# A change to a kernel

A Trainium2 kernel in raw Bass. Each change is traced through the code before it is run; then its result is given, and at the end why.

## The inputs

The reference program's inputs, by name, type and shape:

~~~text
x: float32 [128, 128, 256]
ctx_1024: float32 [128, 128, 256]
mask_1x1xSxS2_ik0: int32 [1, 1, 128, 128]
g_xattn: float32 [1]
g_ffn: float32 [1]
L0_xattn_Wv: float32 [256, 256]
L0_xattn_bv: float32 [256]
L0_xattn_Wk: float32 [256, 256]
L0_xattn_bk: float32 [256]
L0_xattn_Wq: float32 [256, 256]
L0_xattn_bq: float32 [256]
L0_xattn_Wo: float32 [256, 256]
L0_xattn_bo: float32 [256]
L0_ffn_weight: float32 [256, 256]
L0_ffn_aux_weight1: float32 [256, 256]
L0_ffn_aux_weight2: float32 [256, 256]
L0_ffn_bias: float32 [256]
~~~

## The kernel

This version passes the check below. Parts that the changes do not touch are left out, as marked.

~~~python
from contextlib import ExitStack
# ... lines 2 to 7 stand in the diff
ALU = mybir.AluOpType
AX = mybir.AxisListType
P = 128
E = 256
KT = E // P
H = 16
D = E // H
HT = P // D
G = 4
GROUPS = H // G
PAIR = 2
TOK = PAIR * P
UNITS = PAIR * GROUPS
SLOT = 32
# ... lines 22 to 24 left out
def gated_xattn_block(nc, x, ctx, mask, g_xattn, g_ffn, Wv, bv, Wk, bk, Wq, bq, Wo, bo,
                      W1, W2, W3, b_ffn, out):
    N = x.shape[0]
    NP = N // PAIR
    BODY = 4
# ... lines 30 to 32 left out
    with ExitStack() as stack:
        def sb(name, shape, dt=F32):
            return stack.enter_context(nc.sbuf_tensor(name, shape, dt))
        def psum(name, shape):
            return stack.enter_context(nc.psum_tensor(name, shape, F32))
        def sem(name):
            return stack.enter_context(nc.semaphore(name))
        ident = sb("ident", [P, P])
# ... lines 41 to 56 stand in the diff
        gates = sb("gates", [P, 2])
        tgates = sb("tgates", [P, 2])
# ... lines 59 to 73 stand in the diff
        stat6 = sb("stat6", [P, 2, PAIR, 6])
        stat2 = sb("stat2", [P, 2, PAIR, 2])
        ln_t = sb("ln_t", [P, 2, 6, PAIR])
        row_max = [sb(f"row_max{i}", [P, G]) for i in range(2)]
        shifted = [sb(f"shifted{i}", [P, G, P]) for i in range(2)]
        probs = [sb(f"probs{i}", [P, G, P]) for i in range(2)]
        pT = [sb(f"pT{i}", [P, G, P]) for i in range(2)]
# ... lines 81 to 91 stand in the diff
        setup_act = sem("setup_act")
        setup_dve = sem("setup_dve")
        x_landed = [sem(f"x_landed{i}") for i in range(BODY)]
        ctx_landed = [sem(f"ctx_landed{i}") for i in range(2)]
        blocks_landed = [sem(f"blocks_landed{i}") for i in range(2)]
        out_stored = [sem(f"out_stored{i}") for i in range(2)]
# ... lines 98 to 109 stand in the diff
                self.quot, self.rem = quot + rem // BODY if rem // BODY else quot, rem % BODY
                self.n = self.quot * BODY + self.rem if self.rem else self.quot * BODY
                self.known = isinstance(self.n, int)
            def times(self, per, plus):
                return self.quot * (BODY * per) + (self.rem * per + plus)
            def lap(self, ring, per):
                return self.quot * (BODY // ring * per) + (self.rem // ring + 1) * per
            def back(self, k):
                return Pair(self.quot, self.rem - k)
            def exists(self):
                return not self.known or 0 <= self.n < NP
        def turns(eng, body, first=0):
            for t in range(BODY):
                body(Pair(0, t))
            with eng.Fori(1, NP // BODY) as i:
                for r in range(BODY):
                    body(Pair(i, r))
            for t in range(NP, NP + 2):
                body(Pair(t // BODY, t % BODY))
        def wait(eng, semaphore, value):
            if not isinstance(value, int) or value > 0:
# ... lines 131 to 171 stand in the diff
                body(Pair(0, t))
            with sp.Fori(1, NP // BODY - 1) as i:
                for r in range(BODY):
                    body(Pair(i, r))
            for t in range(NP - BODY, NP + 2):
                body(Pair(t // BODY, t % BODY))
            for o in out_stored:
                sp.wait_ge(o, 16 * (NP // 2))
        @block.gpsimd
        def _(pool):
            nc.gpsimd.memset(ident[:], 0.0).then_inc(consts_ready, 1)
# ... lines 183 to 195 stand in the diff
                mean, var = stat2[:, which, :, 0], stat2[:, which, :, 1]
                done = [0]
                def step(out, in0, in1, op):
                    nc.gpsimd.tensor_tensor(out, in0, in1, op).then_inc(pool_step, 1)
                    done[0] += 1
                    pool.wait_ge(pool_step, before + done[0])
                step(vp, var, c_eps[:], ALU.add)
                step(r, vp, c_minus_half[:], ALU.pow)
                for _ in range(NEWTON):
                    step(a, r, r, ALU.mult)
                    step(b, a, vp, ALU.mult)
                    step(a, b, c_minus_half[:], ALU.mult)
                    step(b, a, c_three_halves[:], ALU.add)
                    step(r, r, b, ALU.mult)
                step(a, mean, r, ALU.mult)
                step(nm, c_zero[:], a, ALU.subtract)
                pool.sem_inc(ln_constants, 1)
                assert done[0] == per_ln
            per_ln = 2 + 5 * NEWTON + 2
            def normalise(which, dst, src, ready):
                for b in range(PAIR):
                    last = nc.gpsimd.tensor_scalar(dst[:, b, :], src[:, b, :], ln_t[:, which, 1, b:b + 1],
                                                   ln_t[:, which, 4, b:b + 1], ALU.mult, ALU.add)
# ... lines 219 to 241 stand in the diff
                    nc.gpsimd.tensor_tensor(tg[:], th[:].rearrange("p b e -> p (b e)"), tgates[:, 1:2].to_broadcast([P, PAIR * E]),
                                            ALU.mult).then_inc(pool_step, 1)
                    pool.wait_ge(pool_step, before_2 + STEPS_C)
                    wait(pool, out_stored[c.rem % 2], c.lap(2, 16) - 16)
                    nc.gpsimd.tensor_tensor(res[c.rem % 2][:].rearrange("p b e -> p (b e)"), tg[:],
# ... lines 247 to 273 stand in the diff
                for k in range(KT):
# ... lines 275 to 298 stand in the diff
                            last = nc.tensor.transpose(ps_m[0][:, j * E + k * P:j * E + (k + 1) * P], w[:, k, j * P:(j + 1) * P], ident[:])
                    last.then_inc(setup_pe, 1)
                def product(rhs):
                    for m in range(KT):
                        for k in range(KT):
                            last = nc.tensor.matmul(ps_m[1][:, m * E:(m + 1) * E], wT_s[:, k, m * P:(m + 1) * P], rhs[:, k, :],
                                                    start=(k == 0), stop=(k == KT - 1))
                    last.then_inc(setup_pe, 1)
                transpose_w(w2_s)
                pe.wait_ge(setup_dve, 2)
                product(w3_s)
                pe.wait_ge(setup_dve, 3)
                transpose_w(w1_s)
                pe.wait_ge(setup_dve, 4)
                product(w23_s)
                pe.wait_ge(setup_dve, 5)
                o = ps_m[0][0:1, 0:E]
                nc.tensor.matmul(o, ones_row[0:1, 0:1], bo_raw[:], start=True, stop=False)
# ... lines 317 to 335 stand in the diff
                for h in range(G):
                    last = nc.tensor.transpose(ps_pT[u % 2][:, h, :], probs[u % 2][:, h, :], ident[:])
                last.then_inc(pT_done, 1)
            def weigh_values(b, u):
                n, g = u // GROUPS, u % GROUPS
# ... lines 341 to 350 stand in the diff
                dst = bank_of(f"u{n}", c.back(-2))
                pe.wait_ge(uT_ready, c.times(PAIR, n + 1))
                for g in range(GROUPS):
                    last = nc.tensor.transpose(dst[:, g * P:(g + 1) * P], uT[n][:, g, :], ident[:])
                last.then_inc(u_done, 1)
            def body(t):
                b, c = t.back(1), t.back(2)
                A, B, C = t.exists(), b.exists(), c.exists()
                def attend(u):
                    if B:
                        transpose_probs(b, u)
                    if u > 0 and B:
                        weigh_values(b, u - 1)
                    if u == 0 and C:
                        weigh_values(c, UNITS - 1)
# ... lines 366 to 426 stand in the diff
        @block.scalar
        def _(act):
            act.wait_ge(weights_landed, 16 * 15)
            nc.scalar.activation(tgates[:], gates[:], ACT.Tanh).then_inc(setup_act, 1)
            def flat(a):
# ... lines 432 to 437 stand in the diff
                nc.scalar.activation(flat(probs[u % 2]), flat(shifted[u % 2]), ACT.Exp,
                                     scale=float(D) ** -0.5).then_inc(probs_ready, 1)
            def copy_pT(b, u):
                act.wait_ge(pT_done, b.times(UNITS, u + 1))
                wait(act, pv_done, b.times(UNITS, u - 1))
                copy(flat(pT[u % 2]), flat(ps_pT[u % 2]), pT_ready)
# ... lines 444 to 507 stand in the diff
            dve.wait_ge(weights_landed, 16 * 15)
# ... lines 509 to 531 stand in the diff
                    dve.wait_ge(dve_step, before + done[0])
                def soften(u, stats=None):
                    if stats is not None:
                        which, src, ready = stats
                        for i in range(PAIR):
                            last = nc.vector.bn_stats(stat6[:, which, i, :], src[:, i, :])
                        last.then_inc(dve_step, 1)
                        done[0] += 1
                        if not B:
                            dve.wait_ge(dve_step, before + done[0])
                    if B:
                        maximum(u)
                    if stats is not None:
                        for i in range(PAIR):
                            last = nc.vector.bn_aggr(stat2[:, which, i, :], stat6[:, which, i, :])
                        last.then_inc(ready, 1)
                def maximum(u):
                    dve.wait_ge(s_done, b.times(UNITS, u + 1))
                    step(nc.vector.tensor_reduce(row_max[u % 2][:], ps_s[u % 2][:], axis=AX.X, op=ALU.max))
                    wait(dve, probs_ready, b.times(UNITS, u - 1))
                    nc.vector.tensor_tensor(shifted[u % 2][:], ps_s[u % 2][:], row_max[u % 2][:].unsqueeze(2).to_broadcast([P, G, P]),
                                            ALU.subtract).then_inc(shifted_ready, 1)
                def normalise(n):
# ... lines 555 to 584 stand in the diff
        "L0_ffn_aux_weight1", "L0_ffn_aux_weight2", "L0_ffn_bias"]
def kernel(**inputs):
    import numpy as np
    import concourse.bacc as bacc
# ... lines 589 to 600 left out
~~~

## The check

Each version is built for the chip and then run in the instruction-level simulator with its race detector on. The run must end, and the outputs must be finite and agree with the reference within bounds. A version can fail by a data race, a semaphore race, a deadlock, NaN or inf, wrong values, a read of memory that it has not written, or a refusal by the build. The simulator fills memory that was never written with NaN and refuses most reads of bytes that still belong to an earlier tile.

## Change 1, to the kernel above

~~~diff
--- before.py
+++ after.py
@@ -2,6 +2,7 @@
 import concourse.bass as bass
 from concourse import mybir
 F32 = mybir.dt.float32
+F32R = mybir.dt.float32r
 BF16 = mybir.dt.bfloat16
 I32 = mybir.dt.int32
 ACT = mybir.ActivationFunctionType
@@ -41,16 +42,20 @@
         ident_h = sb("ident_h", [P, P], BF16)
         mask_i = sb("mask_i", [P, P], I32)
         mask_bias = sb("mask_bias", [P, G, P], BF16)
-        wq_s, wk_s, wv_s = (sb(n, [P, KT, E]) for n in ("wq_s", "wk_s", "wv_s"))
+        wq_raw, wk_raw, wv_raw = (sb(n, [P, KT, E]) for n in ("wq_raw", "wk_raw", "wv_raw"))
+        wq_s, wk_s, wv_s, wo_s, wf_s = (sb(n, [P, 2, KT, E], F32R) for n in ("wq_s", "wk_s", "wv_s", "wo_s", "wf_s"))
         wo_raw, w1_s, w2_s, w3_s = (sb(n, [P, KT, E]) for n in ("wo_raw", "w1_s", "w2_s", "w3_s"))
-        wo_s = sb("wo_s", [P, KT, E])
+        wo_g = sb("wo_g", [P, KT, E])
         wT_s = sb("wT_s", [P, KT, E])
         w23_s = sb("w23_s", [P, KT, E])
-        wf_s = sb("wf_s", [P, KT, E])
+        w123_s = sb("w123_s", [P, KT, E])
         bq_s, bk_s, bv_s = (sb(n, [P, KT]) for n in ("bq_s", "bk_s", "bv_s"))
         bo_raw = sb("bo_raw", [1, E])
-        bo_s = sb("bo_s", [1, E])
-        bf_s = sb("bf_s", [1, E])
+        bo_g = sb("bo_g", [1, E])
+        bf_raw = sb("bf_raw", [1, E])
+        bias_low = sb("bias_low", [1, 2, E], F32R)
+        bias_rows = [sb(f"bias_rows{i}", [P, E], F32R) for i in range(2)]
+        ones_sq = sb("ones_sq", [P, P], F32R)
         c_zero, c_eps, c_minus_half, c_three_halves = (sb(n, [P, PAIR]) for n in (
             "c_zero", "c_eps", "c_minus_half", "c_three_halves"))
         ones_row = sb("ones_row", [1, P])
@@ -59,15 +64,15 @@
         x_in = [sb(f"x_in{i}", [P, PAIR, E]) for i in range(BODY)]
         ctx_in = [sb(f"ctx_in{i}", [P, PAIR, E]) for i in range(2)]
         xn = sb("xn", [P, PAIR, E])
-        xT = sb("xT", [P, KT, TOK])
-        cT = sb("cT", [P, KT, TOK])
-        qT = [sb(f"qT{i}", [P, KT, TOK]) for i in range(2)]
-        kT = sb("kT", [P, KT, TOK])
-        k_blocks = [sb(f"k_blocks{i}", [P, KT, HT, TOK]) for i in range(2)]
+        xT = sb("xT", [P, 2, KT, TOK], F32R)
+        cT = sb("cT", [P, 2, KT, TOK], F32R)
+        qT = [sb(f"qT{i}", [P, 2, KT, TOK], F32R) for i in range(2)]
+        kT = sb("kT", [P, 2, KT, TOK], F32R)
+        k_blocks = [sb(f"k_blocks{i}", [P, 2 * KT, HT, TOK], F32R) for i in range(2)]
         v_ones = [sb(f"v_ones{i}", [P, PAIR, H, SLOT]) for i in range(2)]
         y = [sb(f"y{i}", [P, PAIR, E]) for i in range(2)]
         yn = sb("yn", [P, PAIR, E])
-        yT = sb("yT", [P, KT, TOK])
+        yT = sb("yT", [P, 2, KT, TOK], F32R)
         th = sb("th", [P, PAIR, E])
         tg = sb("tg", [P, PAIR * E])
         res = [sb(f"res{i}", [P, PAIR, E]) for i in range(2)]
@@ -81,11 +86,13 @@
         uT = [sb(f"uT{i}", [P, GROUPS, P]) for i in range(2)]
         den_r = [sb(f"den_r{i}", [P, H]) for i in range(2)]
         attn = [sb(f"attn{i}", [P, H, D]) for i in range(2)]
-        aT = sb("aT", [P, KT, TOK])
+        aT = sb("aT", [P, 2, KT, TOK], F32R)
         ps_s = [psum(f"ps_s{i}", [P, G, P]) for i in range(2)]
         ps_pT = [psum(f"ps_pT{i}", [P, G, P]) for i in range(2)]
-        ps_uT = [psum(f"ps_uT{i}", [P, GROUPS, P]) for i in range(2)]
-        ps_m = [psum(f"ps_m{i}", [P, 512]) for i in range(2)]
+        ps_uT = psum("ps_uT", [P, GROUPS, P])
+        ps_m = [psum(f"ps_m{i}", [P, 512]) for i in range(3)]
+        STEPS = ("u0", "xT", "u1", "cT", "aT", "k", "o", "q", "v", "yT", "f")
+        BANK = {name: i % len(ps_m) for i, name in enumerate(STEPS)}
         weights_landed = sem("weights_landed")
         consts_ready = sem("consts_ready")
         setup_pe = sem("setup_pe")
@@ -98,12 +105,15 @@
         (stat1_ready, xn_ready, xT_done, xT_ready, cT_done, cT_ready, k_done, k_ready, q_done, q_ready,
          v_done, v_ready, s_done, shifted_ready, probs_ready, pT_done, pT_ready, pv_done, uT_ready,
          u_done, attn_ready, aT_done, aT_ready, o_done, y_ready, stat2_ready, yn_ready, yT_done, yT_ready,
-         f_done, th_ready, res_ready, dve_step, pool_step, ln_constants) = (sem(n) for n in (
+         f_done, th_ready, res_ready, dve_step, pool_step, ln_constants,
+         xT_high, cT_high, k_high, q_high, aT_high, yT_high, bias_landed) = (sem(n) for n in (
              "stat1_ready", "xn_ready", "xT_done", "xT_ready", "cT_done", "cT_ready", "k_done", "k_ready",
              "q_done", "q_ready", "v_done", "v_ready", "s_done", "shifted_ready", "probs_ready", "pT_done",
              "pT_ready", "pv_done", "uT_ready", "u_done", "attn_ready", "aT_done", "aT_ready", "o_done",
              "y_ready", "stat2_ready", "yn_ready", "yT_done", "yT_ready", "f_done", "th_ready", "res_ready",
-             "dve_step", "pool_step", "ln_constants"))
+             "dve_step", "pool_step", "ln_constants", "xT_high", "cT_high", "k_high", "q_high", "aT_high", "yT_high",
+             "bias_landed"))
+        BIAS_SPLIT, WEIGHTS_SPLIT = 9, 10
         block = stack.enter_context(nc.Block())
         class Pair:
             def __init__(self, quot, rem):
@@ -131,41 +141,49 @@
                 eng.wait_ge(semaphore, value)
         @block.sync
         def _(sp):
-            for dst, src in ((wq_s, Wq), (wk_s, Wk), (wv_s, Wv), (wo_raw, Wo), (w1_s, W1), (w2_s, W2), (w3_s, W3)):
+            for dst, src in ((wq_raw, Wq), (wk_raw, Wk), (wv_raw, Wv), (wo_raw, Wo), (w1_s, W1), (w2_s, W2), (w3_s, W3)):
                 sp.dma_start(dst[:], src.rearrange("(k p) n -> p k n", p=P)).then_inc(weights_landed, 16)
             for dst, src in ((bq_s, bq), (bk_s, bk), (bv_s, bv)):
                 sp.dma_start(dst[:], src.rearrange("(k p) -> p k", p=P), allow_slow_non_contiguous=True).then_inc(weights_landed, 16)
-            for dst, src in ((bo_raw, bo), (bf_s, b_ffn)):
+            for dst, src in ((bo_raw, bo), (bf_raw, b_ffn)):
                 sp.dma_start(dst[:], src.rearrange("(a n) -> a n", a=1)).then_inc(weights_landed, 16)
             for j, src in enumerate((g_xattn, g_ffn)):
                 sp.dma_start(gates[:, j:j + 1], src.rearrange("(a n) -> a n", a=1).to_broadcast([P, 1])).then_inc(weights_landed, 16)
             sp.dma_start(mask_i[:], mask[0, 0]).then_inc(weights_landed, 16)
             def early(value, most):
                 return value if isinstance(value, int) else sp.snap(value, min_val=0, max_val=most)
-            def load(p):
+            def load_x(p):
                 n = early(p.n, NP - 1)
-                x_free, ctx_free = early(p.times(1, -3), NP), early(p.times(1, -1), NP)
-                wait(sp, y_ready, x_free)
+                wait(sp, y_ready, p.times(1, -3))
                 sp.dma_start(x_in[p.rem][:], x_v[:, bass.ds(n, 1)].rearrange("s p b e -> s (p b) e")).then_inc(x_landed[p.rem], 16)
-                wait(sp, cT_done, ctx_free)
+            def load_ctx(p):
+                n = early(p.n, NP - 1)
+                wait(sp, cT_done, p.times(1, -1))
                 sp.dma_start(ctx_in[p.rem % 2][:], ctx_v[:, bass.ds(n, 1)].rearrange("s p b e -> s (p b) e")).then_inc(ctx_landed[p.rem % 2], 16)
             def spread(p):
                 sp.wait_ge(k_ready, p.times(1, 1))
-                for m in range(KT):
-                    for h in range(HT):
-                        sp.dma_start(k_blocks[p.rem % 2][h * D:(h + 1) * D, m, h, :],
-                                     kT[h * D:(h + 1) * D, m, :]).then_inc(blocks_landed[p.rem % 2], 16)
+                for h in range(HT):
+                    rows = slice(h * D, (h + 1) * D)
+                    sp.dma_start(k_blocks[p.rem % 2][rows, :, h, :].bitcast(F32),
+                                 kT[rows, :, :, :].rearrange("d a m n -> d (a m) n").bitcast(F32)).then_inc(blocks_landed[p.rem % 2], 16)
             def store(p):
                 n, written = early(p.n, NP - 1), early(p.times(1, 1), NP)
                 sp.wait_ge(res_ready, written)
                 sp.dma_start(out_v[:, bass.ds(n, 1)].rearrange("s p b e -> s (p b) e"), res[p.rem % 2][:]).then_inc(out_stored[p.rem % 2], 16)
+            sp.wait_ge(setup_dve, BIAS_SPLIT)
+            for i in range(2):
+                sp.dma_start(bias_rows[i][1:2, :].bitcast(F32), bias_low[0:1, i, :].bitcast(F32)).then_inc(bias_landed, 16)
             def body(t):
                 if t.known and t.n == 0:
-                    load(t)
+                    load_ctx(t)
+                    load_x(t)
+                    load_x(t.back(-1))
                 if t.back(-1).exists():
-                    load(t.back(-1))
+                    load_ctx(t.back(-1))
                 if t.exists():
                     spread(t)
+                if t.back(-2).exists():
+                    load_x(t.back(-2))
                 if t.back(2).exists():
                     store(t.back(2))
             for t in range(BODY):
@@ -183,13 +201,16 @@
             nc.gpsimd.memset(ident_h[:], 0.0).then_inc(consts_ready, 1)
             for tile, value in ((c_zero, 0.0), (c_eps, EPS), (c_minus_half, -0.5), (c_three_halves, 1.5)):
                 nc.gpsimd.memset(tile[:], value)
-            nc.gpsimd.memset(ones_row[:], 1.0).then_inc(consts_ready, 1)
-            pool.wait_ge(consts_ready, 3)
+            nc.gpsimd.memset(ones_row[:], 1.0)
+            nc.gpsimd.memset(ones_sq[:].bitcast(F32), 1.0)
+            for i in range(2):
+                nc.gpsimd.memset(bias_rows[i][:].bitcast(F32), 0.0).then_inc(consts_ready, 1)
+            pool.wait_ge(consts_ready, 4)
             for m in (ident, ident_h):
                 nc.gpsimd.affine_select(out=m[:], in_=m[:], compare_op=ALU.not_equal, fill=1.0, base=0,
                                         pattern=[[-1, P]], channel_multiplier=1).then_inc(consts_ready, 1)
             for i in range(2):
-                nc.gpsimd.memset(k_blocks[i][:].rearrange("p a b c -> p (a b c)"), 0.0).then_inc(consts_ready, 1)
+                nc.gpsimd.memset(k_blocks[i][:].rearrange("p a b c -> p (a b c)").bitcast(F32), 0.0).then_inc(consts_ready, 1)
                 nc.gpsimd.memset(v_ones[i][:].rearrange("p a b c -> p (a b c)"), 1.0).then_inc(consts_ready, 1)
             def rstd(which, before):
                 vp, r, a, b, nm = (ln_t[:, which, j, :] for j in range(5))
@@ -219,23 +240,28 @@
                     last.then_inc(ready, 1)
             STEPS_A, STEPS_C = per_ln, per_ln + 1
             def body(t):
-                c = t.back(2)
+                nxt, c = t.back(-1), t.back(2)
                 if t.known:
-                    before_1 = STEPS_A * min(t.n, NP) + STEPS_C * max(0, t.n - 2)
-                    before_2 = before_1 + (STEPS_A if t.exists() else 0)
+                    before_1 = STEPS_A * min(t.n + (t.n > 0), NP) + STEPS_C * max(0, t.n - 2)
+                    before_2 = STEPS_A * min(t.n + 2, NP) + STEPS_C * max(0, t.n - 2)
                 else:
-                    before_1 = t.times(STEPS_A + STEPS_C, -2 * STEPS_C)
-                    before_2 = t.times(STEPS_A + STEPS_C, STEPS_A - 2 * STEPS_C)
-                if t.exists():
-                    pool.wait_ge(stat1_ready, t.times(1, 1))
-                    wait(pool, xT_done, t.times(1, 0))
-                    pool.wait_ge(x_landed[t.rem], t.lap(BODY, 16))
-                    rstd(0, before_1)
-                    normalise(0, xn, x_in[t.rem], xn_ready)
+                    before_1 = t.times(STEPS_A + STEPS_C, STEPS_A - 2 * STEPS_C)
+                    before_2 = t.times(STEPS_A + STEPS_C, 2 * STEPS_A - 2 * STEPS_C)
+                def norm_1(p, before):
+                    wait(pool, xT_done, p.times(1, 0))
+                    pool.wait_ge(x_landed[p.rem], p.lap(BODY, 16))
+                    pool.wait_ge(stat1_ready, p.times(1, 1))
+                    rstd(0, before)
+                    normalise(0, xn, x_in[p.rem], xn_ready)
+                if t.known and t.n == 0:
+                    norm_1(t, 0)
+                    before_1 = STEPS_A
+                if nxt.exists():
+                    norm_1(nxt, before_1)
                 if c.exists():
-                    pool.wait_ge(stat2_ready, c.times(1, 1))
                     wait(pool, yT_done, c.times(1, 0))
                     pool.wait_ge(y_ready, c.times(1, 1))
+                    pool.wait_ge(stat2_ready, c.times(1, 1))
                     rstd(1, before_2)
                     normalise(1, yn, y[c.rem % 2], yn_ready)
                     pool.wait_ge(th_ready, c.times(1, 1))
@@ -247,27 +273,22 @@
                                             y[c.rem % 2][:].rearrange("p b e -> p (b e)"), ALU.add).then_inc(res_ready, 1)
             pool.wait_ge(setup_act, 1)
             turns(pool, body)
-        MISC = [("u0", 0), ("xT", 1), ("u1", 0), ("cT", 1), ("aT", 0), ("k", 1), ("o", 0), ("q", 1), ("v", 0), ("yT", 1), ("f", 0)]
         @block.tensor
         def _(pe):
-            read_by = {"u0": (attn_ready, 2, 1, 2), "u1": (attn_ready, 2, 2, 2), "xT": (xT_ready, 1, 1, 0), "cT": (cT_ready, 1, 1, 0),
-                       "aT": (aT_ready, 1, 1, 2), "k": (k_ready, 2, 2, 0), "o": (y_ready, 1, 1, 2), "q": (q_ready, 2, 2, 0),
-                       "v": (v_ready, 1, 1, 0), "yT": (yT_ready, 1, 1, 2), "f": (th_ready, 1, 1, 2)}
-            read_by["k"] = (k_ready, 1, 1, 0)
-            read_by["q"] = (q_ready, 1, 1, 0)
+            read_by = {"u0": (attn_ready, PAIR, 1, 2), "u1": (attn_ready, PAIR, 2, 2), "xT": (xT_ready, 1, 1, 0),
+                       "cT": (cT_ready, 1, 1, 0), "aT": (aT_ready, 1, 1, 2), "k": (k_ready, 1, 1, 0),
+                       "o": (y_ready, 1, 1, 2), "q": (q_ready, 1, 1, 0), "v": (v_ready, 1, 1, 0),
+                       "yT": (yT_ready, 1, 1, 2), "f": (th_ready, 1, 1, 2)}
             def bank_of(name, t):
-                at = [n for n, _ in MISC].index(name)
-                bank = MISC[at][1]
-                k, turn = at, t
+                k, turn, bank = STEPS.index(name), t, BANK[name]
                 while True:
                     k -= 1
                     if k < 0:
-                        k, turn = len(MISC) - 1, turn.back(1)
+                        k, turn = len(STEPS) - 1, turn.back(1)
                     if turn.known and turn.n < 0:
                         return ps_m[bank]
-                    other, b = MISC[k]
-                    semaphore, per, nth, lag = read_by[other]
-                    if b == bank and turn.back(lag).exists():
+                    semaphore, per, nth, lag = read_by[STEPS[k]]
+                    if BANK[STEPS[k]] == bank and turn.back(lag).exists():
                         pe.wait_ge(semaphore, turn.back(lag).times(per, nth))
                         return ps_m[bank]
             def transposes(dst, src):
@@ -275,24 +296,27 @@
                     for b in range(PAIR):
                         last = nc.tensor.transpose(dst[:, k * TOK + b * P:k * TOK + (b + 1) * P], src[b][:, k * P:(k + 1) * P], ident[:])
                 return last
+            PARTS = ((0, 0), (0, 1), (1, 0))
             def project_T(dst, w, src):
                 for m in range(KT):
-                    for k in range(KT):
-                        last = nc.tensor.matmul(dst[:, m * TOK:(m + 1) * TOK], w[:, k, m * P:(m + 1) * P], src[:, k, :],
-                                                start=(k == 0), stop=(k == KT - 1))
+                    terms = [(k, a, b) for k in range(KT) for a, b in PARTS]
+                    for n, (k, a, b) in enumerate(terms):
+                        last = nc.tensor.matmul(dst[:, m * TOK:(m + 1) * TOK], w[:, a, k, m * P:(m + 1) * P], src[:, b, k, :],
+                                                start=(n == 0), stop=(n == len(terms) - 1))
                 return last
             def project(dst, src, w, bias=None):
-                for b in range(PAIR):
-                    o = dst[:, b * E:(b + 1) * E]
+                for i in range(PAIR):
+                    o = dst[:, i * E:(i + 1) * E]
                     if bias is not None:
-                        nc.tensor.matmul(o, ones_row[:], bias[:], start=True, stop=False)
-                    for k in range(KT):
-                        last = nc.tensor.matmul(o, src[:, k, b * P:(b + 1) * P], w[:, k, :],
-                                                start=(k == 0 and bias is None), stop=(k == KT - 1))
+                        nc.tensor.matmul(o, ones_sq[:], bias[:], start=True, stop=False)
+                    terms = [(k, a, b) for k in range(KT) for a, b in PARTS]
+                    for n, (k, a, b) in enumerate(terms):
+                        last = nc.tensor.matmul(o, src[:, a, k, i * P:(i + 1) * P], w[:, b, k, :],
+                                                start=(n == 0 and bias is None), stop=(n == len(terms) - 1))
                 return last
             def setup():
                 pe.wait_ge(weights_landed, 16 * 15)
-                pe.wait_ge(consts_ready, 9)
+                pe.wait_ge(consts_ready, 10)
                 def transpose_w(w):
                     for k in range(KT):
                         for j in range(KT):
@@ -317,19 +341,22 @@
                 for k in range(KT):
                     last = nc.tensor.matmul(o, bv_s[:, k:k + 1], wo_raw[:, k, :], start=False, stop=(k == KT - 1))
                 last.then_inc(setup_pe, 1)
-                pe.wait_ge(setup_dve, 7)
+                pe.wait_ge(setup_dve, WEIGHTS_SPLIT)
+                pe.wait_ge(bias_landed, 32)
             def scores(b, u):
                 n, g = u // GROUPS, u % GROUPS
                 m, h0 = g * G // HT, g * G % HT
                 if u == 0:
                     pe.wait_ge(q_ready, b.times(1, 1))
-                    pe.wait_ge(blocks_landed[b.rem % 2], b.lap(2, 16 * H))
+                    pe.wait_ge(blocks_landed[b.rem % 2], b.lap(2, 16 * HT))
                 wait(pe, shifted_ready, b.times(UNITS, u - 1))
                 s = ps_s[u % 2]
                 nc.tensor.matmul(s[:], ident_h[:], mask_bias[:], start=True, stop=False)
-                nc.tensor.matmul(s[:], qT[b.rem % 2][:, m, n * P:(n + 1) * P],
-                                 k_blocks[b.rem % 2][:, m, h0:h0 + G, n * P:(n + 1) * P],
-                                 start=False, stop=True).then_inc(s_done, 1)
+                for i, (a, c) in enumerate(PARTS):
+                    last = nc.tensor.matmul(s[:], qT[b.rem % 2][:, a, m, n * P:(n + 1) * P],
+                                            k_blocks[b.rem % 2][:, c * KT + m, h0:h0 + G, n * P:(n + 1) * P],
+                                            start=False, stop=(i == len(PARTS) - 1))
+                last.then_inc(s_done, 1)
             def transpose_probs(b, u):
                 pe.wait_ge(probs_ready, b.times(UNITS, u + 1))
                 wait(pe, pT_ready, b.times(UNITS, u - 1))
@@ -341,10 +368,10 @@
                 if u == 0:
                     pe.wait_ge(v_ready, b.times(1, 1))
                 if g == 0:
-                    wait(pe, uT_ready, b.times(PAIR, n - 1))
+                    wait(pe, uT_ready, b.times(PAIR, n))
                 pe.wait_ge(pT_ready, b.times(UNITS, u + 1))
                 for h in range(G):
-                    last = nc.tensor.matmul(ps_uT[n][h * SLOT:(h + 1) * SLOT, g, :], v_ones[b.rem % 2][:, n, g * G + h, :],
+                    last = nc.tensor.matmul(ps_uT[h * SLOT:(h + 1) * SLOT, g, :], v_ones[b.rem % 2][:, n, g * G + h, :],
                                             pT[u % 2][:, h, :], start=True, stop=True, tile_position=(0, h * SLOT))
                 last.then_inc(pv_done, 1)
             def untranspose(c, n):
@@ -366,61 +393,45 @@
                 def ahead(u):
                     if B and u < UNITS:
                         scores(b, u)
+                def step(name, present, ready, count, work, done):
+                    if present:
+                        dst = bank_of(name, t)
+                        if ready is not None:
+                            pe.wait_ge(ready, count)
+                        work(dst).then_inc(done, 1)
+                def pair_of(tiles):
+                    return lambda dst: transposes(dst, tiles)
+                def plain(src):
+                    return [src[:, i, :] for i in range(PAIR)]
                 ahead(1)
                 if C:
                     untranspose(c, 0)
-                if A:
-                    dst = bank_of("xT", t)
-                    pe.wait_ge(xn_ready, t.times(PAIR, PAIR))
-                    transposes(dst, [xn[:, i, :] for i in range(PAIR)]).then_inc(xT_done, 1)
+                step("xT", A, xn_ready, t.times(PAIR, PAIR), pair_of(plain(xn)), xT_done)
                 attend(0)
                 ahead(2)
                 if C:
                     untranspose(c, 1)
+                step("cT", A, ctx_landed[t.rem % 2], t.lap(2, 16), pair_of(plain(ctx_in[t.rem % 2])), cT_done)
                 attend(1)
                 ahead(3)
-                if A:
-                    dst = bank_of("cT", t)
-                    pe.wait_ge(ctx_landed[t.rem % 2], t.lap(2, 16))
-                    transposes(dst, [ctx_in[t.rem % 2][:, i, :] for i in range(PAIR)]).then_inc(cT_done, 1)
+                step("aT", C, attn_ready, c.times(PAIR, PAIR), pair_of([a[:].rearrange("p h d -> p (h d)") for a in attn]), aT_done)
                 attend(2)
                 ahead(4)
-                if C:
-                    dst = bank_of("aT", t)
-                    pe.wait_ge(attn_ready, c.times(PAIR, PAIR))
-                    transposes(dst, [attn[i][:].rearrange("p h d -> p (h d)") for i in range(PAIR)]).then_inc(aT_done, 1)
-                if A:
-                    dst = bank_of("k", t)
-                    pe.wait_ge(cT_ready, t.times(1, 1))
-                    project_T(dst, wk_s, cT).then_inc(k_done, 1)
+                step("k", A, cT_ready, t.times(1, 1), lambda dst: project_T(dst, wk_s, cT), k_done)
                 attend(3)
                 ahead(5)
-                if C:
-                    dst = bank_of("o", t)
-                    pe.wait_ge(aT_ready, c.times(1, 1))
-                    project(dst, aT, wo_s, bo_s).then_inc(o_done, 1)
-                if A:
-                    dst = bank_of("q", t)
-                    pe.wait_ge(xT_ready, t.times(1, 1))
-                    project_T(dst, wq_s, xT).then_inc(q_done, 1)
+                step("o", C, aT_ready, c.times(1, 1), lambda dst: project(dst, aT, wo_s, bias_rows[0]), o_done)
                 attend(4)
                 ahead(6)
-                if A:
-                    dst = bank_of("v", t)
-                    project(dst, cT, wv_s).then_inc(v_done, 1)
+                step("q", A, xT_ready, t.times(1, 1), lambda dst: project_T(dst, wq_s, xT), q_done)
                 attend(5)
                 ahead(7)
-                if C:
-                    dst = bank_of("yT", t)
-                    pe.wait_ge(yn_ready, c.times(PAIR, PAIR))
-                    transposes(dst, [yn[:, i, :] for i in range(PAIR)]).then_inc(yT_done, 1)
+                step("v", A, cT_ready, t.times(1, 1), lambda dst: project(dst, cT, wv_s), v_done)
+                step("yT", C, yn_ready, c.times(PAIR, PAIR), pair_of(plain(yn)), yT_done)
                 attend(6)
                 if A:
                     scores(t, 0)
-                if C:
-                    dst = bank_of("f", t)
-                    pe.wait_ge(yT_ready, c.times(1, 1))
-                    project(dst, yT, wf_s, bf_s).then_inc(f_done, 1)
+                step("f", C, yT_ready, c.times(1, 1), lambda dst: project(dst, yT, wf_s, bias_rows[1]), f_done)
                 attend(7)
             setup()
             turns(pe, body)
@@ -432,6 +443,16 @@
                 return a[:].rearrange("p a b -> p (a b)")
             def copy(dst, src, ready):
                 nc.scalar.activation(dst, src, ACT.Copy).then_inc(ready, 1)
+            def high(dst, name, done, count, free, freed, ready, bias=None):
+                act.wait_ge(done, count)
+                wait(act, free, freed)
+                src = ps_m[BANK[name]]
+                if bias is None:
+                    last = nc.scalar.activation(dst[:, 0].rearrange("p k n -> p (k n)"), src[:], ACT.Copy)
+                else:
+                    for m in range(KT):
+                        last = nc.scalar.activation(dst[:, 0, m, :], src[:, m * TOK:(m + 1) * TOK], ACT.Identity, bias=bias[:, m:m + 1])
+                last.then_inc(ready, 1)
             def expo(b, u):
                 act.wait_ge(shifted_ready, b.times(UNITS, u + 1))
                 wait(act, pT_done, b.times(UNITS, u - 1))
@@ -444,64 +465,53 @@
             def copy_uT(b, n):
                 act.wait_ge(pv_done, b.times(UNITS, (n + 1) * GROUPS))
                 wait(act, u_done, b.times(PAIR, n - 1))
-                copy(flat(uT[n]), flat(ps_uT[n]), uT_ready)
+                copy(flat(uT[n]), flat(ps_uT), uT_ready)
             def body(t):
                 b, c = t.back(1), t.back(2)
                 A, B, C = t.exists(), b.exists(), c.exists()
                 def attend(u):
+                    if u == 0 and C:
+                        copy_pT(c, UNITS - 1)
+                    if u > 0 and B:
+                        copy_pT(b, u - 1)
                     if B:
                         expo(b, u)
-                        copy_pT(b, u)
                 attend(0)
+                if A:
+                    high(xT, "xT", xT_done, t.times(1, 1), q_done, t.times(1, 0), xT_high)
+                attend(1)
                 if C:
                     copy_uT(c, 1)
                 if A:
-                    act.wait_ge(xT_done, t.times(1, 1))
-                    wait(act, q_done, t.times(1, 0))
-                    copy(flat(xT), ps_m[1][:], xT_ready)
-                attend(1)
+                    high(cT, "cT", cT_done, t.times(1, 1), v_done, t.times(1, 0), cT_high)
                 attend(2)
+                if C:
+                    high(aT, "aT", aT_done, c.times(1, 1), o_done, c.times(1, 0), aT_high)
+                attend(3)
                 if A:
-                    act.wait_ge(cT_done, t.times(1, 1))
-                    wait(act, v_done, t.times(1, 0))
-                    copy(flat(cT), ps_m[1][:], cT_ready)
-                attend(3)
-                if C:
-                    act.wait_ge(aT_done, c.times(1, 1))
-                    wait(act, o_done, c.times(1, 0))
-                    copy(flat(aT), ps_m[0][:], aT_ready)
-                if A:
-                    act.wait_ge(k_done, t.times(1, 1))
                     wait(act, s_done, t.times(UNITS, -UNITS))
                     if not t.known or t.n > 0:
-                        act.wait_ge(blocks_landed[(t.rem - 1) % 2], t.back(1).lap(2, 16 * H))
-                    for m in range(KT):
-                        last = nc.scalar.activation(kT[:, m, :], ps_m[1][:, m * TOK:(m + 1) * TOK], ACT.Identity, bias=bk_s[:, m:m + 1])
-                    last.then_inc(k_ready, 1)
+                        act.wait_ge(blocks_landed[(t.rem - 1) % 2], t.back(1).lap(2, 16 * HT))
+                    high(kT, "k", k_done, t.times(1, 1), cT_ready, t.times(1, 0), k_high, bk_s)
                 attend(4)
+                attend(5)
                 if B:
                     copy_uT(b, 0)
                 if A:
-                    act.wait_ge(q_done, t.times(1, 1))
-                    for m in range(KT):
-                        last = nc.scalar.activation(qT[t.rem % 2][:, m, :], ps_m[1][:, m * TOK:(m + 1) * TOK], ACT.Identity, bias=bq_s[:, m:m + 1])
-                    last.then_inc(q_ready, 1)
-                attend(5)
+                    high(qT[t.rem % 2], "q", q_done, t.times(1, 1), xT_ready, t.times(1, 0), q_high, bq_s)
+                attend(6)
                 if A:
                     act.wait_ge(v_done, t.times(1, 1))
                     wait(act, pv_done, t.times(UNITS, -UNITS))
                     nc.scalar.activation(v_ones[t.rem % 2][:, :, :, 0:D],
-                                         ps_m[0][:].rearrange("p (b h d) -> p b h d", b=PAIR, d=D), ACT.Copy).then_inc(v_ready, 1)
-                attend(6)
+                                         ps_m[BANK["v"]][:].rearrange("p (b h d) -> p b h d", b=PAIR, d=D), ACT.Copy).then_inc(v_ready, 1)
                 if C:
-                    act.wait_ge(yT_done, c.times(1, 1))
-                    wait(act, f_done, c.times(1, 0))
-                    copy(flat(yT), ps_m[1][:], yT_ready)
+                    high(yT, "yT", yT_done, c.times(1, 1), f_done, c.times(1, 0), yT_high)
                 attend(7)
                 if C:
                     act.wait_ge(f_done, c.times(1, 1))
                     wait(act, res_ready, c.times(1, 0))
-                    nc.scalar.activation(flat(th), ps_m[0][:], ACT.Tanh).then_inc(th_ready, 1)
+                    nc.scalar.activation(flat(th), ps_m[BANK["f"]][:], ACT.Tanh).then_inc(th_ready, 1)
             turns(act, body)
         @block.vector
         def _(dve):
@@ -509,23 +519,40 @@
             for h in range(G):
                 last = nc.vector.tensor_scalar(mask_bias[:, h, :], mask_i[:], 0, MASKED, ALU.is_equal, ALU.mult)
             last.then_inc(setup_dve, 1)
-            for n, (dst, bank) in enumerate(((wT_s, 0), (w23_s, 1), (wT_s, 0), (wf_s, 1))):
+            def flat(a):
+                return a.rearrange("p k n -> p (k n)")
+            for n, (dst, bank) in enumerate(((wT_s, 0), (w23_s, 1), (wT_s, 0), (w123_s, 1))):
                 dve.wait_ge(setup_pe, n + 1)
-                nc.vector.tensor_copy(dst[:].rearrange("p k n -> p (k n)"), ps_m[bank][:]).then_inc(setup_dve, 1)
+                nc.vector.tensor_copy(flat(dst[:]), ps_m[bank][:]).then_inc(setup_dve, 1)
             dve.wait_ge(setup_pe, 5)
             dve.wait_ge(setup_act, 1)
-            nc.vector.tensor_scalar(bo_s[:], ps_m[0][0:1, 0:E], tgates[0:1, 0:1], None, ALU.mult).then_inc(setup_dve, 1)
-            nc.vector.tensor_scalar(wo_s[:].rearrange("p k n -> p (k n)"), wo_raw[:].rearrange("p k n -> p (k n)"),
-                                    tgates[:, 0:1], None, ALU.mult).then_inc(setup_dve, 1)
+            nc.vector.tensor_scalar(bo_g[:], ps_m[0][0:1, 0:E], tgates[0:1, 0:1], None, ALU.mult).then_inc(setup_dve, 1)
+            nc.vector.tensor_scalar(flat(wo_g[:]), flat(wo_raw[:]), tgates[:, 0:1], None, ALU.mult).then_inc(setup_dve, 1)
+            dve.wait_ge(consts_ready, 10)
+            dve.wait_ge(setup_dve, 7)
+            biases = ((bias_rows[0], bo_g, 0), (bias_rows[1], bf_raw, 1))
+            weights = ((wq_s, wq_raw), (wk_s, wk_raw), (wv_s, wv_raw), (wo_s, wo_g), (wf_s, w123_s))
+            for rows, src, i in biases:
+                last = nc.vector.tensor_copy(rows[0:1, :], src[:])
+            for dst, src in weights:
+                last = nc.vector.tensor_copy(flat(dst[:, 0]), flat(src[:]))
+            last.then_inc(setup_dve, 1)
+            dve.wait_ge(setup_dve, 8)
+            for rows, src, i in biases:
+                last = nc.vector.tensor_tensor(bias_low[:, i, :], src[:], rows[0:1, :], ALU.subtract)
+            last.then_inc(setup_dve, 1)
+            for dst, src in weights:
+                last = nc.vector.tensor_tensor(flat(dst[:, 1]), flat(src[:]), flat(dst[:, 0]), ALU.subtract)
+            last.then_inc(setup_dve, 1)
             STEPS_A, STEPS_B, STEPS_C = 1, UNITS, 1 + PAIR
             def body(t):
-                b, c = t.back(1), t.back(2)
+                nxt, b, c = t.back(-1), t.back(1), t.back(2)
                 A, B, C = t.exists(), b.exists(), c.exists()
                 done = [0]
                 if t.known:
-                    before = STEPS_A * min(t.n, NP) + STEPS_B * max(0, t.n - 1) + STEPS_C * max(0, t.n - 2)
+                    before = STEPS_A * min(t.n + (t.n > 0), NP) + STEPS_B * max(0, t.n - 1) + STEPS_C * max(0, t.n - 2)
                 else:
-                    before = t.times(STEPS_A + STEPS_B + STEPS_C, -STEPS_B - 2 * STEPS_C)
+                    before = t.times(STEPS_A + STEPS_B + STEPS_C, STEPS_A - STEPS_B - 2 * STEPS_C)
                 def step(inst):
                     inst.then_inc(dve_step, 1)
                     done[0] += 1
@@ -555,30 +582,57 @@
                     if not C:
                         return
                     dve.wait_ge(u_done, c.times(PAIR, n + 1))
-                    u = ps_m[0][:].rearrange("p (h s) -> p h s", s=SLOT)
+                    u = ps_m[BANK[f"u{n}"]][:].rearrange("p (h s) -> p h s", s=SLOT)
                     step(nc.vector.reciprocal(den_r[n][:], u[:, :, D]))
                     wait(dve, aT_done, c.times(1, 0))
                     nc.vector.tensor_tensor(attn[n][:], u[:, :, 0:D], den_r[n][:].unsqueeze(2).to_broadcast([P, H, D]),
                                             ALU.mult).then_inc(attn_ready, 1)
-                stats_1 = stats_2 = None
-                if A:
-                    dve.wait_ge(x_landed[t.rem], t.lap(BODY, 16))
-                    wait(dve, xn_ready, t.times(PAIR, 0))
-                    stats_1 = (0, x_in[t.rem], stat1_ready)
+                def low(dst, name, high_ready, count, ready, bias=None):
+                    dve.wait_ge(high_ready, count)
+                    src = ps_m[BANK[name]]
+                    if bias is None:
+                        last = nc.vector.tensor_tensor(flat(dst[:, 1]), src[:], flat(dst[:, 0]), ALU.subtract)
+                    else:
+                        for m in range(KT):
+                            last = nc.vector.scalar_tensor_tensor(dst[:, 1, m, :], src[:, m * TOK:(m + 1) * TOK], bias[:, m:m + 1],
+                                                                  dst[:, 0, m, :], ALU.add, ALU.subtract)
+                    last.then_inc(ready, 1)
+                def stats_of_x(p):
+                    dve.wait_ge(x_landed[p.rem], p.lap(BODY, 16))
+                    wait(dve, xn_ready, p.times(PAIR, 0))
+                    return 0, x_in[p.rem], stat1_ready
+                def stats_of_y():
+                    wait(dve, yn_ready, c.times(PAIR, 0))
+                    dve.wait_ge(y_ready, c.times(1, 1))
+                    return 1, y[c.rem % 2], stat2_ready
+                if t.known and t.n == 0:
+                    soften(0, stats_of_x(t))
                 for u in range(UNITS):
+                    stats = None
+                    if u == 2 and nxt.exists():
+                        stats = stats_of_x(nxt)
+                    if u == 6 and C:
+                        stats = stats_of_y()
+                    soften(u, stats)
+                    if u in (1, 2):
+                        normalise(u - 1)
+                    if u == 1 and A:
+                        low(xT, "xT", xT_high, t.times(1, 1), xT_ready)
+                    if u == 2 and A:
+                        low(cT, "cT", cT_high, t.times(1, 1), cT_ready)
+                    if u == 3 and C:
+                        low(aT, "aT", aT_high, c.times(1, 1), aT_ready)
+                    if u == 4 and A:
+                        low(kT, "k", k_high, t.times(1, 1), k_ready, bk_s)
                     if u == 5 and C:
-                        yy = y[c.rem % 2]
-                        wait(dve, yn_ready, c.times(PAIR, 0))
-                        dve.wait_ge(y_ready, c.times(1, 1))
-                        stats_2 = (1, yy, stat2_ready)
-                    soften(u, {0: stats_1, 5: stats_2}.get(u))
-                    if u < PAIR:
-                        normalise(u)
-                    if u == 4 and C:
                         dve.wait_ge(o_done, c.times(1, 1))
                         wait(dve, res_ready, c.times(1, -1))
-                        nc.vector.tensor_tensor(y[c.rem % 2][:].rearrange("p b e -> p (b e)"), ps_m[0][:],
-                                                x_in[c.rem][:].rearrange("p b e -> p (b e)"), ALU.add).then_inc(y_ready, 1)
+                        nc.vector.tensor_tensor(flat(y[c.rem % 2][:]), ps_m[BANK["o"]][:], flat(x_in[c.rem][:]),
+                                                ALU.add).then_inc(y_ready, 1)
+                    if u == 6 and A:
+                        low(qT[t.rem % 2], "q", q_high, t.times(1, 1), q_ready, bq_s)
+                if C:
+                    low(yT, "yT", yT_high, c.times(1, 1), yT_ready)
             turns(dve, body)
 _INS = ["x", "ctx_1024", "mask_1x1xSxS2_ik0", "g_xattn", "g_ffn", "L0_xattn_Wv", "L0_xattn_bv", "L0_xattn_Wk",
         "L0_xattn_bk", "L0_xattn_Wq", "L0_xattn_bq", "L0_xattn_Wo", "L0_xattn_bo", "L0_ffn_weight",
~~~

### Trace

1. The diff, in order.
   - F32R is added. Weights split into raw and [P,2,KT,E] F32R pairs, and xT, cT, qT, kT, yT, aT gain a high/low axis.
   - k_blocks becomes [P,2*KT,HT,TOK]. bias_low, bias_rows and ones_sq are new.
   - ps_uT goes from two banks to one and ps_m from two to three, with `STEPS` and `BANK`.
   - Seven semaphores are added.
   - SP: `load` splits into `load_x` and `load_ctx`; spread makes HT DMAs; bias DMAs are new.
   - Pool: more memsets, and norm 1 runs one turn ahead.
   - PE: three-term products, steps placed differently among the `attend` calls, and the `uT_ready` wait changes.
   - ACT: `high`, with copy_pT one unit late.
   - DVE: splits in setup, `low`, and moved stats.

2. Space. PSUM is 2+2+1+3 = 8 banks, exactly the number the Trainium skill gives. SBUF per partition: k_blocks 64 KiB, split weights 20, raw and intermediate weights 22, split activations 28, x/ctx/xn/y/yn/th/tg/res 28, shifted/probs/pT/uT 16, v_ones 8, biases and ones about 8, the rest about 5. Near 199 KiB against roughly 208 usable. It fits by more than 5 KiB.

3. Setup counts. consts_ready: ident and ident_h give 2, the two bias_rows memsets 4 (`wait_ge(consts_ready, 4)`), two affine_selects 6, k_blocks and v_ones 10. PE and DVE wait for 10. setup_dve: mask 1, four copies 5, bo_g 6, wo_g 7, highs 8, bias_low 9, weight lows 10. These match `BIAS_SPLIT, WEIGHTS_SPLIT = 9, 10`, and DVE waits at 7 and 8 before reading its own results. weights_landed is still 7+3+2+2+1 = 15 DMAs.

4. Does anything leave bias_rows unwritten or racing? Pool zeroes all rows, DVE writes row 0 after consts 10, and the DMA writes row 1 after setup_dve 9, which follows that wait. PE waits `bias_landed` 32. All-ones ones_sq sums row 0 plus row 1, hence high plus low. SP's wait for 9 comes before any x load, but DVE setup needs only weights, Pool constants, ACT tanh and PE setup. No cycle.

5. DMA dtype. The Trainium skill says an F32R destination always casts, and casting needs the GpSimd queue. Every SP DMA on F32R bitcasts both sides to F32. The memsets bitcast too. All PSUM readers stay on ACT or DVE, and `low` has one PSUM and one SBUF input. Whether the build wants F32R operands produced only by rounding writers is not shown; 1.0, 0.0 and copies of rounded values are representable anyway.

6. Spread. HT = 8 DMAs replace 16. `lap(2, 16 * HT)` on both PE and ACT gives 128 per visit. kT "(a m)" equals index `c * KT + m` in scores. The ACT wait for t=4 takes n=3: quot 0, rem 3, lap = 256, the second visit of slot 1. Correct.

7. Banks: u0 0, xT 1, u1 2, cT 0, aT 1, k 2, o 0, q 1, v 2, yT 0, f 1. PE issues in that order. Middle-turn waits: cT on attn_ready 2c+1, aT on xT_ready, k on attn_ready 2c+2, o on cT_ready, q on aT_ready, v on k_ready, yT on y_ready, f on q_ready; next turn u0 on yT_ready, xT on th_ready, u1 on v_ready. Each *_ready comes from the last reader, since `low` waits for `high`. At t=1 cT skips the absent u0, yT and o and finds cT(0). At t=NP aT skips xT and finds f. ACT and DVE never meet in a bank, as `low` waits on `high_ready`.

8. Do the odd free waits, cT_ready for kT and xT_ready for qT, leave a write-after-read? They are weak, but before kT ACT waits s_done ≥ 8(t-1) and blocks_landed(t-1). The first ends the readers of qT and k_blocks from t-2; the second ends the DMA reads of kT and implies k_ready, the last DVE read. xT, cT, aT and yT wait on q, v, o and f done, their last PE readers, whose own waits cover DVE.

9. One ps_uT bank. `b.times(PAIR, n)`: for n=1 PE in attend(5) waits 2b+1. ACT supplies it by copy_uT(b,0) after attend(5), needing pv_done 8b+4 (PE attend(4)) and probs/pT of units 4 and 5, none later than PE's own transpose_probs(5). For n=0 PE attend(1) waits 2b = copy_uT(c,1), which ACT does after attend(1); this needs pv_done 8c+8 from PE attend(0). untranspose(c,1), between attend(0) and attend(1), needs the same copy; ACT attend(1) requires only scores 1, issued at ahead(1), and pT_done of unit 0. It closes.

10. Late copy_pT: copy_pT(b,u-1) runs before expo(b,u); weigh_values(b,u-1) runs in PE attend(u) after transpose(u), whose probs come right after. copy_pT(b,4) waits pv_done 8b+3, already issued. Unit 7 is handled next turn, also at t=NP+1 with B false.

11. Rest of the cycle in a middle turn. DVE: u=1 u0 and xT low, u=2 stats(t+1), u1, cT, u=3 aT, u=4 kT, u=5 y, u=6 stats of y and q, then yT. PE yT precedes attend(6) and needs yn, which needs stats issued in soften(6), whose scores(6) were issued after attend(4). q_high follows ACT attend(5), before v. scores(t,0) needs q_ready from u=6 and shifted 8t-1 from maximum(6). f needs yT_ready after soften(7), whose scores 7 come after attend(5). No loop of waits appears.

12. Step counters. DVE before: t=0 does 2, t=1 starts at 2 and adds 9, t=2 starts 3+8 = 11 and adds 12, t=3 starts 4+16+3 = 23. Loop form t+1+8(t-1)+3(t-2) agrees. Pool: t=0 does 2A, t=2 starts 3A with before_2 4A, t=3 starts 4A+C. At t=NP-1 before_2 is A·NP+C(NP-3). Agreed.

13. Loads. x(t+2) waits y_ready t-1, the y of t-2 made in turn t, the slot's previous user. x(t+1), wanted at u=2, was loaded in turn t-1; t=0 loads x 0 and 1. ctx(t+1) waits cT_done t, so its slot is read. Tail loads are dropped by exists().

14. Values: high·high + high·low + low·high leaves only low·low out, a small error. Start and stop flags bracket each group once.

15. Weighing: nothing fails on the traced lines. The riskiest new access is the reuse of the single ps_uT bank, closed by `wait(pe, uT_ready, b.times(PAIR, n))`. The leftover risk is a build rule on F32R. The forecast is a pass.

Verdict before the run: it passes the check (chance of passing: 77 in 100).

### Result

The version deadlocked.

~~~text
DeadlockException: Deadlock detected!
simulate(): machine quiescent with 13 timeline(s) still parked — deadlock:
  The program has branches, so an instruction said to be still to come may never run.
  Core 0: PL is stuck at I-836 (RegisterAlu, just before kernel.py:220): x_landed0 (Sem105) is 256 and must be >= 272. Everything found on this core that adds to it has run; SP I-223 (DMACopy, kernel.py:158) is the last in program order.
  Core 0: DVE is stuck at I-4574 (RegisterAlu, just before kernel.py:564): x_landed0 (Sem105) is 256 and must be >= 272. Everything found on this core that adds to it has run; SP I-223 (DMACopy, kernel.py:158) is the last in program order.
  Core 0: PE is stuck at I-2649 (Matmult, kernel.py:297): attn_ready (Sem135) is 123 and must be >= 124. DVE I-4174 (TensorTensor, kernel.py:588) adds 1 on each pass of its loop, and DVE is stuck in that loop at I-4574; 11 more instructions would add to it.
  Core 0: SP is stuck at I-303 (DMACopy, kernel.py:167): k_ready (Sem122) is 63 and must be >= 64. DVE I-4239 (TensorScalarPtr, kernel.py:597) adds 1 on each pass of its loop, and DVE is stuck in that loop at I-4574; 3
~~~

## Trying a fix

PL and DVE both want `x_landed0` at 272; every load that adds to it has run, giving 256. 256 is 16 loads, pairs 0, 4, to 60. With BODY = 4, `lap(BODY, 16)` gives 272 only for pair 64. SP's wait for `k_ready` 64 and PE's for `attn_ready` 124 (c = 61) both belong to turn 63, so NP is 64. `turns` runs turn 63 inside `Fori(1, NP // BODY)`. There `known` is false, so `nxt.exists()` returns True for pair 64, which is never loaded. The change's `nxt = t.back(-1)` in Pool and DVE set this off. The last BODY turns must be unrolled with known numbers, as SP already does. `turns` is the one place that mends both engines; PE and ACT look only backwards.

~~~diff
--- before.py
+++ after.py
@@ -132,8 +132,8 @@
             for t in range(BODY):
                 body(Pair(0, t))
-            with eng.Fori(1, NP // BODY) as i:
+            with eng.Fori(1, NP // BODY - 1) as i:
                 for r in range(BODY):
                     body(Pair(i, r))
-            for t in range(NP, NP + 2):
+            for t in range(NP - BODY, NP + 2):
                 body(Pair(t // BODY, t % BODY))
         def wait(eng, semaphore, value):
~~~

Turns 60 to 63 become known, so `nxt.exists()` is false at 63 and neither engine waits for pair 64. The known step formulas match: DVE starts turn 60 at 61 + 8·59 + 3·58 either way, and Pool's minimum with NP caps at turn 63. No memory or semaphore is added, only instructions. The remaining risk is a fault in the last turns, or in the values, that the deadlock hid. A pass is likely. Chance of passing: 86 in 100.

The patched version passed the check.

The run confirms that the end of the loop was the fault and that the last turns and the values hold in the simulator; a chip was not tried. The patch cures it and adds no order. It costs four more unrolled turns in each of the four engine programs that use `turns`, though PE and ACT needed none. Only turn NP-1 of Pool and DVE needed known numbers; the loop runs BODY turns a trip, so four turns left it.

## Why change 1 failed

The rule comes from the code: `not self.known` makes `exists()` true for every pair with a register index, so it can drop a pair past the end only in an unrolled turn. Before the change Pool and DVE used only pair t and earlier ones, all real up to NP-1. A chip would be harmed too: the Trainium skill's page on debugging hangs lists an unsatisfiable semaphore wait as a cause.

The trace in hindsight. Step 13 went wrong: "x(t+1), wanted at u=2, was loaded in turn t-1" was not tried on the last loop turn. "Tail loads are dropped by exists()" holds for SP, whose last turns are known. That the waits of Pool and DVE are dropped with the loads was assumed.

Step 12 made the same slip: "At t=NP-1 before_2 is A·NP+C(NP-3)" uses the known branch. In the failing version turn NP-1 takes the loop branch, which gives A(NP+1)+C(NP-3), one norm too many. The extra A was the sign of the pair that does not exist. In the patched version the known branch applies.

The printed lines sufficed: the bound of the loop in `turns`, the return line of `exists()`, the new `nxt.exists()`, and SP's shorter loop.

Step 11's "No loop of waits appears" covered a middle turn; the fault is a wait that no increment supplies, at the last loop turn. Step 15's "nothing fails on the traced lines" is therefore false: the waits for pair 64 stand on those lines.

To carry over. When a stage is moved one pair ahead inside a loop with register indices, run the last loop trip by hand: an existence test that is true for unknown indices does not drop the pair past the end, so compare each engine's loop bound with its look-ahead and the producer's.
